# Reordered merge of gathered neighbour rows in the GpSimd max-aggregation loop

A Trainium2 kernel in raw Bass, reviewed for correctness before it was run.

## The reference

~~~python
import numpy as np
import jax
import jax.numpy as jnp
def _softmax(x, axis=-1):
    return jax.nn.softmax(x, axis=axis)
def _gelu(x):
    return jax.nn.gelu(x, approximate=True)
def _silu(x):
    return jax.nn.silu(x)
def _sigmoid(x):
    return jax.nn.sigmoid(x)
def _layernorm(x, axis=-1, eps=1e-5):
    m = jnp.mean(x, axis=axis, keepdims=True)
    v = jnp.var(x, axis=axis, keepdims=True)
    return (x - m) / jnp.sqrt(v + eps)
def _scatter_add(tgt, idx, src, axis=0):
    return tgt.at[idx].add(src)
def _segment_sum(src, seg, n):
    return jax.ops.segment_sum(src, seg, n)
kernel_name = 'mk_adj_preln_d4_adj_128_148598'
def setup_inputs(seed: int = 0):
    np.random.seed(seed)
    _w = jnp.asarray
    def _rec_inputs():
        import jax
        import jax.numpy as jnp
        _gk = jax.random.key(seed)
        x = -0.000929 + 1 * jax.random.normal(jax.random.fold_in(_gk, 1), (8, 2048, 128), jnp.float32)
        _a = jax.random.bernoulli(jax.random.fold_in(_gk, 2), 0.00390625, (8, 2048, 2048))
        adj = _a.astype(jnp.int32)
        return x, adj
    x, adj = _rec_inputs()
    def _L0_gnn_setup():
        import jax, jax.numpy as jnp
        import numpy as np
        ALPHA = 0.2
        NEG = -9000000000000000.0
        key = jax.random.key(seed)
        ks = jax.random.split(key, 6)
        B, N, F, H, D = (16, 512, 128, 8, 32)
        x = jax.random.normal(ks[0], (B, N, F), dtype=jnp.float32)
        adj = jax.random.randint(ks[1], (B, N, N), 0, 2, dtype=jnp.int32)
        W1 = jax.random.normal(ks[2], (H, F, D), dtype=jnp.float32) * (1.414 * (6.0 / (F + D)) ** 0.5)
        a1 = jax.random.normal(ks[3], (H, 2 * D), dtype=jnp.float32) * 0.2
        W2 = jax.random.normal(ks[4], (H * D, F), dtype=jnp.float32) * (1.414 * (6.0 / (H * D + F)) ** 0.5)
        a2 = jax.random.normal(ks[5], (2 * F,), dtype=jnp.float32) * 0.2
        return {'x': x, 'adj': adj, 'W1': W1, 'a1': a1, 'W2': W2, 'a2': a2}
    _L0_gnn_all = _L0_gnn_setup()
    _L0_gnn_in = {k: v for k, v in _L0_gnn_all.items() if k in ('W1', 'a1', 'W2', 'a2', )}
    del _L0_gnn_all
    def _L1_gnn_setup():
        import jax, jax.numpy as jnp
        import numpy as np
        IN_F = 128
        OUT_F = 128
        EPS = 1e-05
        NEG = -1e+30
        key = jax.random.key(seed)
        ks = jax.random.split(key, 8)
        B, N = (2, 1024)
        h = jax.random.normal(ks[0], (B, N, IN_F), dtype=jnp.float32)
        adj = jax.random.randint(ks[1], (B, N, N), 0, 2, dtype=jnp.int32)
        s = (6.0 / (IN_F + OUT_F)) ** 0.5
        W_self = jax.random.uniform(ks[2], (IN_F, OUT_F), jnp.float32, -s, s)
        W_neigh = jax.random.uniform(ks[3], (IN_F, OUT_F), jnp.float32, -s, s)
        b_self = jnp.zeros((OUT_F,), jnp.float32)
        b_neigh = jnp.zeros((OUT_F,), jnp.float32)
        gamma = jnp.ones((OUT_F,), jnp.float32)
        beta = jnp.zeros((OUT_F,), jnp.float32)
        return {'h': h, 'adj': adj, 'W_self': W_self, 'b_self': b_self, 'W_neigh': W_neigh, 'b_neigh': b_neigh, 'gamma': gamma, 'beta': beta}
    _L1_gnn_all = _L1_gnn_setup()
    _L1_gnn_in = {k: v for k, v in _L1_gnn_all.items() if k in ('W_self', 'b_self', 'W_neigh', 'b_neigh', 'gamma', 'beta', )}
    del _L1_gnn_all
    def _L2_gnn_setup():
        import jax, jax.numpy as jnp
        import numpy as np
        B, N, IN_DIM, OUT_DIM, HEADS = (8, 2048, 128, 128, 4)
        HEAD_DIM = OUT_DIM // HEADS
        NEG_BIG = -9000000000000000.0
        key = jax.random.key(seed)
        k1, k2, k3, k4 = jax.random.split(key, 4)
        h = jax.random.normal(k1, (B, N, IN_DIM), dtype=jnp.float32)
        A = jax.random.randint(k2, (B, N, N), 0, 2, dtype=jnp.int32)
        w_bound = (6.0 / (IN_DIM + OUT_DIM)) ** 0.5
        W = jax.random.uniform(k3, (IN_DIM, OUT_DIM), minval=-w_bound, maxval=w_bound, dtype=jnp.float32)
        a_bound = (6.0 / (2 * HEAD_DIM + 1)) ** 0.5
        a = jax.random.uniform(k4, (2 * HEAD_DIM, 1), minval=-a_bound, maxval=a_bound, dtype=jnp.float32)
        return {'h': h, 'A': A, 'W': W, 'a': a}
    _L2_gnn_all = _L2_gnn_setup()
    _L2_gnn_in = {k: v for k, v in _L2_gnn_all.items() if k in ('W', 'a', )}
    del _L2_gnn_all
    def _L3_gnn_setup():
        import jax, jax.numpy as jnp
        import numpy as np
        BATCH, SEQ, D_IN, D_OUT = (32, 1024, 128, 128)
        NEG_SLOPE = 0.1
        key = jax.random.key(seed)
        k1, k2, k3, k4 = jax.random.split(key, 4)
        nodes = jax.random.normal(k1, (BATCH, SEQ, D_IN), dtype=jnp.float32)
        adjacent = jax.random.randint(k2, (BATCH, SEQ, SEQ), 0, 2, dtype=jnp.int32)
        W = jax.random.normal(k3, (D_IN, D_OUT), dtype=jnp.float32) / np.sqrt(D_IN)
        B = jax.random.normal(k4, (D_IN, D_OUT), dtype=jnp.float32) / np.sqrt(D_IN)
        return {'nodes': nodes, 'adjacent': adjacent, 'W': W, 'B': B}
    _L3_gnn_all = _L3_gnn_setup()
    _L3_gnn_in = {k: v for k, v in _L3_gnn_all.items() if k in ('W', 'B', )}
    del _L3_gnn_all
    return {
        "x": x,
        "adj": adj,
        "L0_gnn_W1": _L0_gnn_in["W1"],
        "L0_gnn_a1": _L0_gnn_in["a1"],
        "L0_gnn_W2": _L0_gnn_in["W2"],
        "L0_gnn_a2": _L0_gnn_in["a2"],
        "L1_gnn_W_self": _L1_gnn_in["W_self"],
        "L1_gnn_b_self": _L1_gnn_in["b_self"],
        "L1_gnn_W_neigh": _L1_gnn_in["W_neigh"],
        "L1_gnn_b_neigh": _L1_gnn_in["b_neigh"],
        "L1_gnn_gamma": _L1_gnn_in["gamma"],
        "L1_gnn_beta": _L1_gnn_in["beta"],
        "L2_gnn_W": _L2_gnn_in["W"],
        "L2_gnn_a": _L2_gnn_in["a"],
        "L3_gnn_W": _L3_gnn_in["W"],
        "L3_gnn_B": _L3_gnn_in["B"],
    }
def reference(x, adj, L0_gnn_W1, L0_gnn_a1, L0_gnn_W2, L0_gnn_a2, L1_gnn_W_self, L1_gnn_b_self, L1_gnn_W_neigh, L1_gnn_b_neigh, L1_gnn_gamma, L1_gnn_beta, L2_gnn_W, L2_gnn_a, L3_gnn_W, L3_gnn_B):
    import jax
    import jax.numpy as jnp
    def _L0_gnn_ref(x, adj, W1, a1, W2, a2):
        import jax, jax.numpy as jnp
        import numpy as np
        ALPHA = 0.2
        NEG = -9000000000000000.0
        mask = adj > 0
        h = jnp.einsum('bnf,hfd->bhnd', x, W1)
        D = h.shape[-1]
        f1 = jnp.einsum('bhnd,hd->bhn', h, a1[:, :D])
        f2 = jnp.einsum('bhnd,hd->bhn', h, a1[:, D:])
        e = jax.nn.leaky_relu(f1[..., :, None] + f2[..., None, :], ALPHA)
        e = jnp.where(mask[:, None, :, :], e, NEG)
        att = jax.nn.softmax(e, axis=-1)
        hp = jnp.einsum('bhij,bhjd->bhid', att, h)
        hp = jax.nn.elu(hp)
        B, H, N, Dh = hp.shape
        xc = hp.transpose(0, 2, 1, 3).reshape(B, N, H * Dh)
        h2 = jnp.einsum('bnk,kc->bnc', xc, W2)
        C = h2.shape[-1]
        g1 = jnp.einsum('bnc,c->bn', h2, a2[:C])
        g2 = jnp.einsum('bnc,c->bn', h2, a2[C:])
        e2 = jax.nn.leaky_relu(g1[:, :, None] + g2[:, None, :], ALPHA)
        e2 = jnp.where(mask, e2, NEG)
        att2 = jax.nn.softmax(e2, axis=-1)
        hp2 = jnp.einsum('bij,bjc->bic', att2, h2)
        return jax.nn.elu(hp2) + x
    def _L1_gnn_ref(h, adj, W_self, b_self, W_neigh, b_neigh, gamma, beta):
        import jax, jax.numpy as jnp
        import numpy as np
        IN_F = 128
        OUT_F = 128
        EPS = 1e-05
        NEG = -1e+30
        dtype = h.dtype
        N = adj.shape[-1]
        eye = jnp.eye(N, dtype=dtype)
        adj_ns = adj.astype(dtype) * (1.0 - eye)
        mask = adj_ns > 0
        cand = jnp.where(mask[..., None], h[:, None, :, :], jnp.asarray(NEG, dtype))
        mx = cand.max(axis=2)
        has_neigh = mask.any(axis=-1, keepdims=True)
        neigh_agg = jnp.where(has_neigh, mx, h)
        self_feat = jnp.einsum('bnf,fo->bno', h, W_self) + b_self
        neigh_feat = jnp.einsum('bnf,fo->bno', neigh_agg, W_neigh) + b_neigh
        out = self_feat + neigh_feat
        mu = out.mean(axis=-1, keepdims=True)
        var = out.var(axis=-1, keepdims=True)
        out = (out - mu) * jax.lax.rsqrt(var + EPS) * gamma + beta
        return jax.nn.relu(out)
    def _L2_gnn_ref(h, A, W, a):
        import jax, jax.numpy as jnp
        import numpy as np
        B, N, IN_DIM, OUT_DIM, HEADS = (8, 2048, 128, 128, 4)
        HEAD_DIM = OUT_DIM // HEADS
        NEG_BIG = -9000000000000000.0
        batch, n, _ = h.shape
        Wh = (h @ W).reshape(batch, n, HEADS, HEAD_DIM).transpose(2, 0, 1, 3)
        Wh1 = Wh @ a[:HEAD_DIM, :]
        Wh2 = Wh @ a[HEAD_DIM:, :]
        e = Wh1 + jnp.swapaxes(Wh2, 2, 3)
        e = jnp.where(e > 0, e, 0.2 * e)
        e = jnp.where(A[None] > 0, e, NEG_BIG)
        attn = jax.nn.softmax(e, axis=-1)
        h_prime = attn @ Wh
        h_prime = h_prime.transpose(1, 2, 0, 3).reshape(batch, n, OUT_DIM)
        return h_prime
    def _L3_gnn_ref(nodes, adjacent, W, B):
        import jax, jax.numpy as jnp
        import numpy as np
        BATCH, SEQ, D_IN, D_OUT = (32, 1024, 128, 128)
        NEG_SLOPE = 0.1
        mask = (adjacent != 0).astype(nodes.dtype)
        counts = mask.sum(axis=1)
        pooled = jnp.einsum('boi,bod->bid', mask, nodes)
        pooled = jnp.where(counts[..., None] > 0, pooled / jnp.maximum(counts, 1.0)[..., None], jnp.zeros((), dtype=nodes.dtype))
        updated = nodes @ B + pooled @ W
        return jax.nn.leaky_relu(updated, negative_slope=NEG_SLOPE)
    h = jnp.maximum(_layernorm(x, axis=-1), 0.0)
    x = x + _L0_gnn_ref(h, adj, L0_gnn_W1, L0_gnn_a1, L0_gnn_W2, L0_gnn_a2)
    h = jnp.maximum(_layernorm(x, axis=-1), 0.0)
    x = x + _L1_gnn_ref(h, adj, L1_gnn_W_self, L1_gnn_b_self, L1_gnn_W_neigh, L1_gnn_b_neigh, L1_gnn_gamma, L1_gnn_beta)
    h = jnp.maximum(_layernorm(x, axis=-1), 0.0)
    x = x + _L2_gnn_ref(h, adj, L2_gnn_W, L2_gnn_a)
    h = jnp.maximum(_layernorm(x, axis=-1), 0.0)
    x = x + _L3_gnn_ref(h, adj, L3_gnn_W, L3_gnn_B)
    return x
_drawn_inputs = setup_inputs
def setup_inputs(seed=0):
    import zlib
    import numpy as np
    out = dict(_drawn_inputs(seed))
    spreads = {'L1_gnn_b_self': (0.0, 0.731),
     'L1_gnn_b_neigh': (0.0, 0.7),
     'L1_gnn_gamma': (1.0, 0.2),
     'L1_gnn_beta': (0.0, 0.378)}
    factors = {'L2_gnn_a': 2.821}
    for name, (base, spread) in spreads.items():
        noise = np.random.default_rng([zlib.crc32(name.encode()), seed]).standard_normal(out[name].shape)
        drawn = base * np.exp(spread * noise) if base else spread * noise
        out[name] = jnp.asarray(drawn.astype(out[name].dtype))
    for name, factor in factors.items():
        out[name] = (out[name] * factor).astype(out[name].dtype)
    return out
~~~

## The kernel before

This version passed the check below.

Parts that the change does not touch are left out, as marked.

~~~python
from contextlib import ExitStack
import concourse.bass as bass
from concourse import mybir
ALU = mybir.AluOpType
ACT = mybir.ActivationFunctionType
AX = mybir.AxisListType.X
F8 = mybir.dt.float8e4
F32, BF16, F16 = mybir.dt.float32, mybir.dt.bfloat16, mybir.dt.float16
U8, I8, U32, I32 = mybir.dt.uint8, mybir.dt.int8, mybir.dt.uint32, mybir.dt.int32
P = 128
EPS = 1e-5
SLOPE = 0.2
SLOPE3 = 0.1
GQ, GD = 40.0, 10.0
KEYS = 8
ONE8 = 56
NEG8 = 184
NO_SIGN = 0x7F7F7F7F
RING = 8
LOADS = 14
class Layer:
    def __init__(self, name, H, D, KB):
# ... lines 23 to 28 left out
def build(nc, x, adj, W1, a1, W2, a2, Wself, bself, Wneigh, bneigh, gamma, beta, WC, aC, W3, B3, out):
    B, N, F = x.shape
    T = N // P
    LA = Layer("gat_heads", W1.shape[0], W1.shape[2], 1)
    LB = Layer("gat_out", 1, F, W1.shape[0] * W1.shape[2] // P)
    LC = Layer("gat_mid", 4, WC.shape[1] // 4, 1)
    HIDDEN = LA.H * LA.D
    KW = N + KEYS
    SP3 = 3 * F + 2
    ROUNDS = B * T * N // KEYS
    SHARE = 2 * T // LA.H
    LIST_ALL, LIST_LA, LIST_LC = (0, 4), (0, 2), (LA.H + 1, 3)
    LIST_LB, LIST_L3 = LA.H, T - 1
    END_AT = 2
    EXP_AT = 5
    SPLIT_AT = (6, 10, 13)
    ROUND_AT = (10, 13, T - 1)
    assert LIST_LC[0] + LC.H // 2 * LIST_LC[1] == LIST_L3 and LA.H // 2 * LIST_ALL[1] == T
    with ExitStack() as ctx:
        def sb(name, shape, dt=F32):
            return ctx.enter_context(nc.sbuf_tensor(name, shape, dt))
        def sem(name):
            return ctx.enter_context(nc.semaphore(name))
        A = sb("A", [P, T, N], U8)
        AT = sb("AT", [P, T, N], U8)
        X = sb("X", [P, T, F])
# ... lines 55 to 57 left out
        Agg = sb("Agg", [P, T, F])
        best = sb("best", [P, KEYS, F])
        G = sb("G", [P, KEYS, F])
        idx = sb("idx", [P, 2, KEYS], U32)
        key = sb("key", [P, KW], F16)
        Zs = sb("Zs", [P, T * 2 * LA.C])[:, :]
# ... lines 64 to 111 left out
        base = sb("base", [1, 1])
        keys8 = sb("keys8", [P, KEYS])
        found_idx = sb("found_idx", [P, KEYS], U32)
        stage_i32 = Rb[:, :, :].bitcast(I32)
        xc = xcbuf[:, :].rearrange("p (t c) -> p t c", t=T)
# ... lines 117 to 120 left out
        Y = xcbuf[:, 0:T * F].rearrange("p (t f) -> p t f", t=T)
# ... lines 122 to 124 left out
        free_P = {LA: 2 * T, LB: 4, LC: 2 * T}
        marks = [half[:, k * (N // 4):(k + 1) * (N // 4)].bitcast(I32)
                 for half in (Hn2[:, :, :].rearrange("p t f -> p (t f)"), Pbuf[:, 0, :]) for k in range(4)]
        V = {L: [buffer[:, :, :].rearrange("p t f -> p (t f)").bitcast(BF16)[:, 0:T * 2 * L.G].rearrange("p (t x) -> p t x", t=T)
                 for buffer in pair] for L, pair in ((LA, (X2, Hn)), (LC, (X, Hn)))}
# ... lines 130 to 132 left out
        ps = ctx.enter_context(nc.psum_tensor("ps", [P, 8, 512], F32))
        psb = ps[:, :, :].rearrange("p b c -> p (b c)").bitcast(BF16).rearrange("p (b c) -> p b c", b=4)
        table = nc.dram_tensor("table", [N + 1, F], F32, kind="Internal").ap()
        x1 = nc.dram_tensor("x1", [B, P, T * F], F32, kind="Internal").ap()
        h1 = nc.dram_tensor("h1", [B, P, T * F], F32, kind="Internal").ap()
        bytes_A = nc.dram_tensor("bytes_A", [B * T, P, N], U8, kind="Internal").ap()
        bytes_AT = nc.dram_tensor("bytes_AT", [B * T, P, N], U8, kind="Internal").ap()
        lists = nc.dram_tensor("lists", [ROUNDS + 2, P, KEYS], U32, kind="Internal").ap()
        h0 = nc.dram_tensor("h0", [P, T * F], F32, kind="Internal").ap()
        rrows = nc.dram_tensor("rrows", [3, 8, N], F32, kind="Internal").ap()
        w_in = sem("w_in")
        w_fold = sem("w_fold")
        cchain = sem("cchain")
        consts = sem("consts")
        ready = sem("ready")
        settled = sem("settled")
        zero_in = sem("zero_in")
        x_in = sem("x_in")
        x1_out = sem("x1_out")
        bytes_out = sem("bytes_out")
        x1_in = sem("x1_in")
        A_in = sem("A_in")
        h0_out = sem("h0_out")
        h0_in = sem("h0_in")
        AT_in = sem("AT_in")
        adj_in = [sem("adj_in0"), sem("adj_in1")]
        cast_done = sem("cast_done")
        bf_done = sem("bf_done")
        at_ps = sem("at_ps")
        at_done = sem("at_done")
        dg_done = sem("dg_done")
        deg_ps = sem("deg_ps")
        cum_ps = sem("cum_ps")
        lv = sem("lv")
        ln = [dict(root=sem(f"ln{k}_root"), st=sem(f"ln{k}_stats"), v=sem(f"ln{k}_chain"), h=sem(f"ln{k}_done")) for k in range(5)]
        S = {L: {k: sem(f"{L.name}_{k}") for k in (
            "T",
            "hT",
            "W",
            "ev",
            "row",
            "v",
            "hs",
            "hsc",
            "cb",
            "exp",
            "rst",
            "rin0", "rin1",
            "p",
            "pe",
            "sg",
            "sv",
            "sa",
            "e",
            "pv",
        )} for L in (LA, LB, LC)}
        tab_in = sem("tab_in")
        keyed = sem("keyed")
        found = sem("found")
        removed = sem("removed")
        idx_ready = sem("idx_ready")
        list_in = sem("list_in")
        idx_in = [sem("idx_in0"), sem("idx_in1")]
        got = [sem(f"got{s}") for s in range(KEYS)]
        merged = sem("merged")
        tree = sem("tree")
        maxima = sem("maxima")
        M = {m: {k: sem(f"{m}_{k}") for k in ("T", "hT", "W", "ev", "y")} for m in ("sage", "pool")}
        part = sem("part")
        rest_done = sem("rest_done")
        ones3 = sem("ones3")
        pool_ps = sem("pool_ps")
        pool_v = sem("pool_v")
        x_done = sem("x_done")
        out_done = sem("out_done")
        LN_CHAIN, LV_CHAIN, POOL_CHAIN, MERGE, TREE = 7, 12, 4, 6, 10
        PREP_CHAIN, EXPS, PAIRS = 9, 4, T // 2
        POST = {LA: 11, LB: 9, LC: 9}
        MINNED = {LA: 9, LB: 6}
        SPLITS, ROUNDED = 4, 3
        def plain(eng):
            eng.wait_ge(ready, 1)
        def settle(eng):
            eng.sem_inc(settled, 1)
        class Chain:
            def __init__(self, eng, s, start, total):
                self.eng, self.s, self.start, self.total, self.n = eng, s, start, total, 0
            def __call__(self, ins):
                self.n += 1
                ins.then_inc(self.s, 1)
                plain(self.eng)
                self.eng.wait_ge(self.s, self.start + self.n)
            def end(self):
                assert self.n == self.total, (self.n, self.total)
        def pipeline(eng, load, heads_of, beside, middle, last_layer):
            load(0, True)
            heads_of(0, True)
            beside(0, None)
            if B > 1:
                load(1, False)
                heads_of(1, False)
            if B > 2:
                with eng.Fori(0, B - 2) as b:
                    beside(b + 1, b)
                    middle(b, False)
                    last_layer(b, b + 2, False)
                    heads_of(b + 2, False)
            if B > 1:
                beside(B - 1, B - 2)
                middle(B - 2, False)
                last_layer(B - 2, None, False)
            beside(None, B - 1)
            middle(B - 1, True)
            last_layer(B - 1, None, True)
        block = ctx.enter_context(nc.Block())
        @block.sync
        def _(sp):
            loads = (
                (Wf[LA]["cat"][:, 0, 0:HIDDEN].rearrange("p (h d) -> p h d", h=LA.H), W1.rearrange("h f d -> f h d")),
                (Wf[LB]["cat"][:, :, 0:F], W2.rearrange("(k p) c -> p k c", p=P)),
                (Wf[LC]["cat"][:, 0, 0:F], WC),
                (Wsn[:, 0, :], Wself), (Wsn[:, 1, :], Wneigh), (W3s[:, 0, :], B3), (W3s[:, 1, :], W3),
                (rowsb[:, 0, :], bself.partition_broadcast(P)), (rowsb[:, 1, :], bneigh.partition_broadcast(P)),
                (rowsb[:, 2, :], gamma.partition_broadcast(P)), (rowsb[:, 3, :], beta.partition_broadcast(P)),
                (Pbuf[:, 0, 0:2 * HIDDEN], a1.rearrange("h d -> (h d)").partition_broadcast(P)),
                (Pbuf[:, 1, 0:2 * F], a2.partition_broadcast(P)),
                (Pbuf[:, 1, 512:512 + 2 * LC.D], aC.rearrange("d o -> (d o)").partition_broadcast(P)),
            )
            assert len(loads) == LOADS
            for dst, src in loads:
                sp.dma_start(dst, src).then_inc(w_in, 16)
            sp.wait_ge(ready, 1)
            sp.dma_start(table[0:1, :], zero_row[:, :]).then_inc(zero_in, 16)
            sp.wait_ge(zero_in, 16)
            def of(array, n):
                return array[bass.ds(n, 1)].rearrange("o p c -> (o p) c")
            def tile_of(buffer, t):
                return buffer[:, bass.ds(t, 1), :].rearrange("p o c -> p (o c)")
            def flat(buffer):
                return buffer[:, :, :].rearrange("p t f -> p (t f)")
            def exponentials(L, li, b):
                s = S[L]
                plain(sp)
                sp.wait_ge(s["exp"], b * EXPS + EXPS)
                sp.dma_start(rrows[li, 0:L.H, :].rearrange("h (t p) -> (h t) p", p=P), turned[0:L.H * T, :]).then_inc(s["rst"], 16)
                plain(sp)
                sp.wait_ge(s["rst"], b * 16 + 16)
                settle(sp)
            def head_rows(L, li, b, h, u):
                s = S[L]
                plain(sp)
# ... lines 284 to 307 left out
            def heads_of(b, alone):
# ... lines 309 to 318 left out
                plain(sp)
                sp.wait_ge(lv, b * LV_CHAIN + LV_CHAIN)
                settle(sp)
                def spill(hh):
# ... lines 323 to 338 left out
                sp.dma_start(flat(Hn), h0).then_inc(h0_in, 16)
                if not alone:
                    restore(b, b)
            def beside(b, other):
# ... lines 343 to 346 left out
                sp.dma_start(Rb[:, 0, :], rrows[1, 0, :].partition_broadcast(P)).then_inc(S[LB]["rin0"], 16)
                if other is not None:
                    store_lists(b, LIST_LB)
                plain(sp)
                sp.wait_ge(ln[1]["h"], b * T + T)
                sp.dma_start(of(h1, b), flat(Hn)).then_inc(x1_out, 16)
                sp.dma_start(of(x1, b), flat(X)).then_inc(x1_out, 16)
                if other is not None:
                    plain(sp)
                    sp.wait_ge(maxima, b)
# ... lines 357 to 370 left out
            def middle(b, alone):
# ... lines 372 to 376 left out
                for pair in range(LC.H // 2):
                    for u in range(2):
                        if not alone:
                            head_lists((b + 1, *LIST_LC), pair, u)
                        if pair < LC.H // 2 - 1:
                            head_rows(LC, 2, b, pair * 2 + u + 2, u)
                plain(sp)
                sp.wait_ge(S[LC]["pe"], b * (LC.H * T) + LC.H * T + free_P[LC])
                settle(sp)
                with sp.Fori(0, T) as t:
                    sp.dma_start(tile_of(AT, t), of(bytes_A, b * T + t)).then_inc(A_in, 16)
            def last_layer(b, following, alone):
                if following is not None:
                    plain(sp)
                    sp.wait_ge(S[LC]["pe"], b * (LC.H * T) + LC.H * T + free_P[LC])
                    settle(sp)
                    load(following, False)
                plain(sp)
                sp.wait_ge(x_done, b + 1)
                sp.dma_start(out[bass.ds(b, 1)].rearrange("o (t p) f -> p (o t) f", p=P), X2[:, :, :]).then_inc(out_done, 16)
            sp.sem_inc(out_done, 16)
            pipeline(sp, load, heads_of, beside, middle, last_layer)
            sp.wait_ge(out_done, B * 16 + 16)
        @block.gpsimd
        def _(pool):
            built = [0]
            def c(ins):
                built[0] += 1
                ins.then_inc(cchain, 1)
                pool.wait_ge(cchain, built[0])
            c(pool.memset(ones[:, :], 1.0))
            c(pool.memset(shiftq[:, :], GQ))
            c(pool.memset(shiftd[:, :], GD))
            c(pool.memset(eps[:, :], EPS))
            c(pool.memset(zero_row[:, :], 0.0))
            c(pool.memset(base[:, :], 0.0))
            c(pool.affine_select(out=ident[:, :], in_=ones[:, :], compare_op=ALU.is_equal, fill=0.0, base=0,
                                 pattern=[[-1, P]], channel_multiplier=1))
            c(pool.affine_select(out=before[:, :], in_=ones[0:T, 0:T + 1], compare_op=ALU.is_gt, fill=0.0, base=0,
                                 pattern=[[1, T + 1]], channel_multiplier=-1))
            c(pool.tensor_copy(identb[:, :], ident[:, :]))
            c(pool.affine_select(out=offdiag[:, :], in_=ones[:, :], compare_op=ALU.not_equal, fill=0.0, base=0,
                                 pattern=[[-1, P]], channel_multiplier=1))
            numbers = Rb[:, 0, :].bitcast(I32)
            c(pool.iota(numbers, [[1, N]], base=1, channel_multiplier=0))
            c(pool.tensor_copy(iota[:, :], numbers))
            c(pool.iota(tmpi[:, :], [[P, T]], base=1, channel_multiplier=1))
            pool.tensor_copy(selfidx[:, :], tmpi[:, :]).then_inc(consts, 1)
            def greater(v, a, b):
                v(pool.tensor_tensor(b, b, a, ALU.subtract))
                settle(pool)
                v(pool.tensor_scalar(b, b, 3.0e38, 0.0, ALU.min, ALU.max))
                v(pool.tensor_tensor(a, a, b, ALU.add))
            def fetch(r, slot):
                plain(pool)
                pool.wait_ge(list_in, r * 16 + 32)
                pool.dma_start(idx[:, slot, :], lists[bass.ds(r, 1)].rearrange("o p k -> (o p) k")).then_inc(idx_in[slot], 16)
            def rows_of(fetched, slot, dst):
                plain(pool)
                pool.wait_ge(idx_in[slot], fetched * 16)
                settle(pool)
                for k in range(KEYS):
                    pool.indirect_dma_start(
                        out=dst[:, k, :], out_offset=None, in_=table,
                        in_offset=bass.IndirectOffsetOnAxis(ap=idx[:, slot, k:k + 1], axis=0)).then_inc(got[k], 16)
            def number(b, t):
                return pool.value_load(cum[0:1, bass.ds(b * (T + 1) + t, 1)], min_val=0, max_val=ROUNDS)
            def tile(b, t, last):
                lo, hi = number(b, t), number(b, t + 1)
                fetch(lo if last else lo + 1, 1)
                rows_of(b * T + t + 1, 0, best)
                if last:
                    plain(pool)
                    pool.wait_ge(idx_in[1], lo * 16 + 16)
                pool.sem_inc(merged, MERGE)
                with pool.Fori(lo + 1, hi) as r:
                    if last:
                        fetch(r, 1)
                    rows_of(r + 1 if last else r, 1, G)
                    v = Chain(pool, merged, r * MERGE, MERGE)
                    for half in range(2):
                        plain(pool)
                        for k in range(half * KEYS // 2, (half + 1) * KEYS // 2):
                            pool.wait_ge(got[k], r * 16 + 16)
                        if half == 1 and not last:
                            fetch(r + 1, 1)
                        part = slice(half * KEYS // 2, (half + 1) * KEYS // 2)
                        greater(v, best[:, part, :], G[:, part, :])
                    v.end()
                    settle(pool)
                if not last:
                    fetch(hi, 0)
                v = Chain(pool, tree, (b * T + t) * TREE, TREE)
                for width in (4, 2, 1):
                    greater(v, best[:, 0:width, :], best[:, width:2 * width, :])
                settle(pool)
                v(pool.tensor_copy(Agg[:, bass.ds(t, 1), :].rearrange("p o f -> p (o f)"), best[:, 0, :]))
                v.end()
                if not last:
                    plain(pool)
                    pool.wait_ge(idx_in[1], hi * 16)
                settle(pool)
            def gather(b):
                plain(pool)
                pool.wait_ge(tab_in, b * 16 + 16)
                settle(pool)
                fetch(number(b, 0), 0)
                with pool.Fori(0, T - 1) as t:
                    tile(b, t, False)
                tile(b, T - 1, True)
                pool.sem_inc(maxima, 1)
            gather(0)
            if B > 1:
                with pool.Fori(0, B - 1) as b:
                    plain(pool)
                    pool.wait_ge(M["sage"]["T"], b * T + T)
                    gather(b + 1)
        @block.scalar
        def _(act):
            def norm(k, b, src, dst, func):
                plain(act)
                act.wait_ge(ln[k]["v"], b * LN_CHAIN + 5)
                act.activation(small[:, 4, :], small[:, 4, :], ACT.Sqrt, bias=eps[:, 0:1], scale=1.0 / F).then_inc(ln[k]["root"], 1)
                plain(act)
                act.wait_ge(ln[k]["v"], (b + 1) * LN_CHAIN)
                with act.Fori(0, T) as t:
                    act.activation(dst[:, bass.ds(t, 1), :], src[:, bass.ds(t, 1), :], func,
                                   bias=small[:, 1, bass.ds(t, 1)], scale=small[:, 0, bass.ds(t, 1)]).then_inc(ln[k]["h"], 1)
            def prepare(L, b):
                s = S[L]
                groups = T // L.group
                for g in range(groups):
                    plain(act)
                    act.wait_ge(s["T"], b * groups + (g + 1))
                    act.activation(Pflat[:, g * 512:(g + 1) * 512], ps[:, g % 2, :], ACT.Copy).then_inc(s["hT"], 1)
                plain(act)
                act.wait_ge(s["v"], b * PREP_CHAIN + 6)
                act.activation(Rc[:, 0:L.H * T].rearrange("p (h t) -> p t h", t=T), f2c[:, :, L.H:2 * L.H],
                               ACT.Exp, bias=shiftq[:, 0:1], scale=1.0).then_inc(s["exp"], 1)
                act.activation(q[:, :, 0:L.H], f2c[:, :, 0:L.H], ACT.Exp, bias=shiftq[:, 0:1], scale=1 - SLOPE).then_inc(s["exp"], 1)
                act.activation(d[:, :, 0:L.H], f2c[:, :, 0:L.H], ACT.Exp, bias=shiftd[:, 0:1], scale=SLOPE).then_inc(s["exp"], 1)
                plain(act)
                act.wait_ge(s["row"], b + 1)
                act.activation(turned[0:L.H * T, :], ps[0:L.H * T, 4, 0:P], ACT.Copy).then_inc(s["exp"], 1)
                plain(act)
                act.wait_ge(s["hs"], b + 1)
                act.activation(hsum[:, 0:L.H * L.C], ps[:, 6, 0:L.H * L.C], ACT.Copy).then_inc(s["hsc"], 1)
            def elu_exp(L, n, h):
                plain(act)
                act.wait_ge(S[L]["pv"], n * POST[L] + MINNED[L] + 2 * POST[L])
                E = xc[:, :, h * L.D:(h + 1) * L.D] if L is LA and isinstance(h, int) else \
                    xc[:, :, bass.ds(h * L.D, L.D)] if L is LA else xcbuf[:, T * F:2 * T * F]
                act.activation(E, E, ACT.Exp).then_inc(S[L]["e"], 1)
            def rounded(L, m, u, k):
                s = S[L]
                plain(act)
                act.wait_ge(s["sv"], m * SPLITS + k + 2)
                if k == 0:
                    act.wait_ge(s["pe"], m * T + T)
                v = V[L][u].rearrange("p t (g s c) -> p t g s c", g=2, s=3)[:, :, :, k, :]
                act.activation(v, Zs.rearrange("p (t g c) -> p t g c", t=T, g=2), ACT.Copy).then_inc(s["sa"], 1)
            def signs(L, b, h, u, following, ended):
                s, n = S[L], b * L.H + h
                hs = slice(h, h + 1) if isinstance(h, int) else bass.ds(h, 1)
                plain(act)
                act.wait_ge(s[f"rin{u}"], b * (L.H // 2 * 16) + (h - u) * 8 + 16)
                for jb in range(T):
                    plain(act)
                    act.wait_ge(s["pe"], n * T + (jb + 1 + 2 * T - RING))
                    act.activation(marks[(u * T + jb) % RING].bitcast(I8), Rb[:, u, :], ACT.Sign,
                                   bias=q[:, jb, hs], scale=-1.0).then_inc(s["sg"], 1)
                    if jb == EXP_AT and ended and L is LA:
                        elu_exp(LA, n - 1, h - 1)
                    if following:
# ... lines 551 to 553 left out
            def heads(L, b):
# ... lines 555 to 562 left out
                if L is LA:
                    elu_exp(LA, b * LA.H + LA.H - 1, LA.H - 1)
            def sage_operands(b, part):
                s = M["sage"]
                for p in part:
                    plain(act)
                    act.wait_ge(s["T"], b * T + (p * 2 + 2))
# ... lines 570 to 572 left out
            def operands(m, b, results, following=None):
                with act.Fori(0, T // 2) as tt:
                    if following is not None:
                        cast(following, tt)
                    for u in range(2):
# ... lines 578 to 609 left out
            def heads_of(b, alone):
                norm(0, b, X, Hn, ACT.Relu)
                prepare(LA, b)
                plain(act)
                act.wait_ge(lv, b * LV_CHAIN + LV_CHAIN)
                settle(act)
                plain(act)
                act.wait_ge(h0_out, b * 16 + 16)
                if not (alone or (isinstance(b, int) and b == 1)):
                    act.wait_ge(out_done, b * 16)
                settle(act)
                heads(LA, b)
            def beside(b, other):
                if b is not None:
                    prepare(LB, b)
                if other is not None:
                    sage_operands(other, range(T // 4))
                if b is not None:
                    elu_exp(LB, b, 0)
                if other is not None:
                    sage_operands(other, range(T // 4, T // 2))
                if b is not None:
                    norm(1, b, X, Hn, ACT.Relu)
                if other is not None:
                    norm(4, other, Y, Y, ACT.Identity)
                    norm(2, other, X2, Hn2, ACT.Relu)
# ... lines 636 to 642 left out
            def last_layer(b, following, alone):
                norm(3, b, X2, Hn2, ACT.Relu)
                plain(act)
                act.wait_ge(ln[3]["h"], b * T + T)
                act.activation(PS3[:, :, 0:F], Hn2[:, :, :], ACT.Copy).then_inc(part, 1)
                for k in (1, 2):
                    plain(act)
                    act.wait_ge(rest_done, b * 2 + k)
                    act.activation(PS3[:, :, k * F:(k + 1) * F], rest, ACT.Copy).then_inc(part, 1)
                if not alone:
                    store_lists(b + 1, LIST_L3)
                plain(act)
                act.wait_ge(part, b * 3 + 3)
                operands("pool", b, True, following)
            act.sem_inc(cast_done, 2)
# ... lines 658 to 667 left out
        def _(dve):
# ... lines 669 to 676 left out
            def deviations(k, b):
                plain(dve)
                dve.wait_ge(ln[k]["st"], (b + 1) * T)
                v = Chain(dve, ln[k]["v"], b * LN_CHAIN, LN_CHAIN)
                mean_e, m2_e, mean_o, m2_o = (stats[:, :, i] for i in (1, 2, 4, 5))
                v(dve.tensor_tensor(small[:, 2, :], mean_e, mean_o, ALU.add))
# ... lines 683 to 739 left out
            def split(L, m, h, u, k):
# ... lines 741 to 744 left out
                if k == 0:
                    hs = slice(h, h + 1) if isinstance(h, int) else bass.ds(h, 1)
                    w = WH(L)[:, :, hs, :].rearrange("p t o c -> p t (o c)")
                    dve.tensor_tensor(z[:, :, 0, :], w, q[:, :, hs].broadcast_to([P, T, C]), ALU.mult).then_inc(s["sv"], 1)
# ... lines 749 to 764 left out
            def finish_head(L, h, hn, lone):
# ... lines 766 to 784 left out
                v(dve.tensor_tensor(o, o, rden[:, :].rearrange("p (t o) -> p t o", o=1).broadcast_to([P, T, D]), ALU.mult))
                at = slice(h * D, (h + 1) * D) if isinstance(h, int) else bass.ds(h * D, D)
                if L is LC:
                    v(dve.tensor_tensor(X2[:, :, at], X2[:, :, at], o, ALU.add))
                else:
                    E = xc[:, :, at]
# ... lines 791 to 796 left out
            def finish(L, hn, lone, between):
# ... lines 798 to 803 left out
                Z = Pflat[:, 0:T * C]
                E = xcbuf[:, T * F:2 * T * F].rearrange("p (t c) -> p t c", c=L.D)
# ... lines 806 to 858 left out
            def list_tiles(b, tiles, begin):
                parts = [part for t in tiles for part in list_tile(b, t)]
                return [(begin + k * (T - 1 - begin) // (len(parts) - 1), part) for k, part in enumerate(parts)]
            def list_tile(b, t):
                lo = []
# ... lines 864 to 903 left out
            for L, av in ((LA, Pbuf[:, 0, 0:2 * HIDDEN].rearrange("p (h e d) -> p h e d", h=LA.H, e=2)),
# ... lines 905 to 907 left out
                for k in range(L.KB):
                    for e, dst in ((0, w["f1"]), (1, w["f2"])):
                        wv = w["cat"][:, k, 0:L.H * L.D].rearrange("p (h d) -> p h d", h=L.H)
                        pv = prod[:, 0:L.H * L.D].rearrange("p (h d) -> p h d", h=L.H)
                        vec = av[:, :, e, :] if L is not LC else av[:, 0:1, e, :].broadcast_to([P, L.H, L.D])
                        f(dve.tensor_tensor(pv, wv, vec, ALU.mult))
                        f(dve.tensor_reduce(dst[:, k, :], pv, AX, ALU.add))
# ... lines 915 to 924 left out
            dve.sem_inc(M["sage"]["ev"], 2)
            dve.sem_inc(pool_v, 2 * POOL_CHAIN)
            dve.memset(keys8[:, :], 0.0).then_inc(ready, 1)
            dve.wait_ge(ready, 1)
# ... lines 929 to 944 left out
            def heads_of(b, alone):
                plain(dve)
                dve.wait_ge(x_in, (b + 1) * T * 16)
                statistics(0, b, X)
                v = Chain(dve, lv, b * LV_CHAIN, LV_CHAIN)
                plain(dve)
                dve.wait_ge(dg_done, (b + 1) * T)
# ... lines 952 to 958 left out
                v(dve.tensor_reduce(mdeg[:, 0:1], ps[0:T, 6, 0:P], AX, ALU.max))
                v(dve.tensor_scalar(mdegi[:, 0:1], mdeg[:, 0:1], float(KEYS - 1), None, ALU.add))
                v(dve.tensor_scalar(mdegi[:, 1:2], mdegi[:, 0:1], 3, None, ALU.arith_shift_right))
                v(dve.tensor_scalar(mdeg[:, 1:2], mdegi[:, 1:2], 2.0, None, ALU.max))
# ... lines 963 to 968 left out
                v.end()
                if not (alone or (isinstance(b, int) and b == 1)):
                    plain(dve)
                    dve.wait_ge(out_done, b * 16)
# ... lines 973 to 978 left out
            def beside(b, other):
# ... lines 980 to 983 left out
                else:
                    prepare(LB, b)
                    weigh(LB, 0, (b + 1) * 16, slice(0, 1), b,
                          () if other is None else list(zip((3, 5, 7), list_tile(b, LIST_LB))))
                    finish(LB, b, lone, products)
                    statistics(1, b, X)
                if other is not None:
                    plain(dve)
                    dve.wait_ge(M["sage"]["ev"], other * T + (T + 2))
# ... lines 993 to 1015 left out
            def last_layer(b, following, alone):
                statistics(3, b, X2)
                dve.memset(PS3[:, :, 3 * F:SP3], 1.0).then_inc(ones3, 1)
                plain(dve)
                dve.wait_ge(part, b * 3 + 1)
                dve.tensor_tensor(rest, Hn2[:, :, :], PS3[:, :, 0:F], ALU.subtract).then_inc(rest_done, 1)
                plain(dve)
                dve.wait_ge(part, b * 3 + 2)
                dve.tensor_tensor(rest, rest, PS3[:, :, F:2 * F], ALU.subtract).then_inc(rest_done, 1)
                if not alone:
                    for work in list_tile(b + 1, LIST_L3):
                        work()
                with dve.Fori(0, T // 2) as tt:
                    for u in range(2):
                        n = b * T + tt * 2 + u
                        plain(dve)
                        dve.wait_ge(pool_ps, n + 1)
                        v = Chain(dve, pool_v, (n + 2) * POOL_CHAIN, POOL_CHAIN)
                        v(dve.tensor_scalar(count[:, u, :], ps[:, 4 + u, 3 * F:3 * F + 1], 1.0, None, ALU.max))
                        v(dve.reciprocal(count[:, u, :], count[:, u, :]))
                        v(dve.tensor_reduce(pooled[:, u, :], ps[:, 4 + u, 0:3 * F].rearrange("p (k f) -> p f k", k=3), AX, ALU.add))
                        v(dve.tensor_scalar(pooled[:, u, :], pooled[:, u, :], count[:, u, :], None, ALU.mult))
                        v.end()
                    if following is not None:
                        take(following, tt)
                v = Chain(dve, M["pool"]["y"], b, 1)
# ... lines 1042 to 1047 left out
        def _(pe):
            def prepare(L, b, source, arrived, alone=False):
                s, w = S[L], Wf[L]
                W = L.H * L.D + 2 * L.H
# ... lines 1052 to 1122 left out
            def sums(L, hn):
                s = S[L]
                for jb in range(T):
# ... lines 1126 to 1128 left out
                    for i in range(T):
                        c0 = i % L.per_bank * L.width
                        ins = pe.matmul(ps[:, i // L.per_bank, c0:c0 + L.width], tiles_P[jb % free_P[LB]][:, i * P:(i + 1) * P], rhs,
                                        start=(jb == 0 and i % L.per_bank == 0), stop=(jb == T - 1), skip_group_check=True)
                    ins.then_inc(s["pe"], 1)
            def head(L, hn, u):
# ... lines 1135 to 1137 left out
                for jb in range(T):
                    k = u * T + jb
                    v = V[L][u][:, jb, :]
                    greater = marks[k % RING].bitcast(F8)
                    plain(pe)
                    pe.wait_ge(s["p"], hn * T + (jb + 1))
                    settle(pe)
                    for i in range(T):
                        if jb == 0 and i % (T // 2) == 0:
                            plain(pe)
                            pe.wait_ge(s["pv"], (hn + 1) * POST[L] + (1 + i // (T // 2)))
                            settle(pe)
                        at = slice(i * P, (i + 1) * P)
                        both = ps[:, i // 2, i % 2 * 256:i % 2 * 256 + 256].rearrange("p (g x) -> p g x", g=2)
                        first = jb == 0 and i % 2 == 0
                        pe.matmul(both[:, :, 0:G], greater[:, at], v.rearrange("p (g x) -> p g x", g=2),
                                  start=first, stop=False, skip_group_check=True)
                        ins = pe.matmul(both[:, 0, 0:G], A8[:, jb, at], v[:, 0:G], start=False, stop=jb == T - 1, skip_group_check=True)
# ... lines 1156 to 1163 left out
            def square(m, b, weights, following=None):
                s = M[m]
                for tt in range(T // 2):
                    if m == "pool":
                        for u in range(2):
                            n = b * T + tt * 2 + u
                            plain(pe)
                            pe.wait_ge(pool_v, n * POOL_CHAIN + POOL_CHAIN)
                            settle(pe)
                            for k in range(T):
# ... lines 1174 to 1176 left out
                            ins.then_inc(pool_ps, 1)
                        if following is not None:
                            transposed(following, tt, 0)
                    for u in range(2):
# ... lines 1181 to 1183 left out
                        if m == "pool":
                            pe.wait_ge(pool_v, (n + 3) * POOL_CHAIN)
                        pe.transpose(ps[:, u, 0:P], Hn2[:, tt * 2 + u, :], ident[:, :])
                        sec = pooled[:, u, :] if m == "pool" else Agg[:, tt * 2 + u, :]
                        pe.transpose(ps[:, u, P:2 * P], sec, ident[:, :]).then_inc(s["T"], 1)
                    if following is not None:
                        transposed(following, tt, 1)
                    for u in range(2):
# ... lines 1192 to 1216 left out
            def heads_of(b, alone):
# ... lines 1218 to 1222 left out
                plain(pe)
                pe.wait_ge(lv, b * LV_CHAIN + 9)
                settle(pe)
                pe.matmul(ps[0:1, 5, 0:T + 1], mdeg[:, 1:2], before[:, :], start=True, stop=True).then_inc(cum_ps, 1)
                heads(LA, b)
            def beside(b, other):
# ... lines 1229 to 1234 left out
                sums(LB, b)
                if other is not None:
                    plain(pe)
                    pe.wait_ge(S[LB]["hsc"], b + 1)
# ... lines 1239 to 1242 left out
            def last_layer(b, following, alone):
                plain(pe)
                pe.wait_ge(part, (b + 1) * 3)
                pe.wait_ge(ones3, b + 1)
                pe.wait_ge(A_in, (b + 1) * (T * 16))
                square("pool", b, W3s, following)
            pipeline(pe, load, heads_of, beside, middle, last_layer)
_INS = ["x", "adj", "L0_gnn_W1", "L0_gnn_a1", "L0_gnn_W2", "L0_gnn_a2", "L1_gnn_W_self", "L1_gnn_b_self", "L1_gnn_W_neigh",
        "L1_gnn_b_neigh", "L1_gnn_gamma", "L1_gnn_beta", "L2_gnn_W", "L2_gnn_a", "L3_gnn_W", "L3_gnn_B"]
def kernel(**inputs):
# ... lines 1253 to 1257 left out
    for name in _INS:
        a = np.ascontiguousarray(inputs[name])
        arrays["in_" + name] = a
        args.append(nc.dram_tensor("in_" + name, a.shape, mybir.dt.from_np(a.dtype), kind="ExternalInput").ap())
    out = nc.dram_tensor("out", inputs["x"].shape, F32, kind="ExternalOutput").ap()
# ... lines 1263 to 1266 left out
~~~

## The change

Each round after a tile's first gathers eight neighbour rows per node into `G`, and these are merged into the running maxima in `best`. The new order first folds the upper half of `best` into its lower half, which needs no row of the current round and can run while `G` is still arriving. It then merges the lower half of `G` and copies the upper half of `G` into `best` for the next round to fold. A round now takes seven chained instructions, so `MERGE` becomes 7.

~~~diff
--- before.py
+++ after.py
@@ -204,9 +204,9 @@
         pool_ps = sem("pool_ps")
         pool_v = sem("pool_v")
         x_done = sem("x_done")
         out_done = sem("out_done")
-        LN_CHAIN, LV_CHAIN, POOL_CHAIN, MERGE, TREE = 7, 12, 4, 6, 10
+        LN_CHAIN, LV_CHAIN, POOL_CHAIN, MERGE, TREE = 7, 12, 4, 7, 10
         PREP_CHAIN, EXPS, PAIRS = 9, 4, T // 2
         POST = {LA: 11, LB: 9, LC: 9}
         MINNED = {LA: 9, LB: 6}
         SPLITS, ROUNDED = 4, 3
@@ -453,16 +453,24 @@
                     if last:
                         fetch(r, 1)
                     rows_of(r + 1 if last else r, 1, G)
                     v = Chain(pool, merged, r * MERGE, MERGE)
-                    for half in range(2):
-                        plain(pool)
-                        for k in range(half * KEYS // 2, (half + 1) * KEYS // 2):
-                            pool.wait_ge(got[k], r * 16 + 16)
-                        if half == 1 and not last:
-                            fetch(r + 1, 1)
-                        part = slice(half * KEYS // 2, (half + 1) * KEYS // 2)
-                        greater(v, best[:, part, :], G[:, part, :])
+                    low, high = slice(0, KEYS // 2), slice(KEYS // 2, KEYS)
+                    plain(pool)
+                    for k in range(KEYS):
+                        pool.wait_ge(got[k], r * 16)
+                    greater(v, best[:, low, :], best[:, high, :])
+                    plain(pool)
+                    for k in range(KEYS // 2):
+                        pool.wait_ge(got[k], r * 16 + 16)
+                    greater(v, best[:, low, :], G[:, low, :])
+                    plain(pool)
+                    for k in range(KEYS // 2, KEYS):
+                        pool.wait_ge(got[k], r * 16 + 16)
+                    if not last:
+                        fetch(r + 1, 1)
+                    settle(pool)
+                    v(pool.tensor_copy(best[:, high, :], G[:, high, :]))
                     v.end()
                     settle(pool)
                 if not last:
                     fetch(hi, 0)
~~~

## The check

The check is the build for the chip, then a run in the instruction-level simulator with its race detector on. The run must end, and the outputs must be finite and agree with the reference within bounds. The ways it can end:

A. it passes
B. a data race: two accesses to the same memory (SBUF, PSUM or DRAM) that nothing orders, a PSUM bank conflict among them
C. a semaphore race: a wait that different increments can meet, or an increment or clear that is not ordered with a wait and can change what the wait sees
D. deadlock or hang: instructions wait on each other for ever, whether the build finds the cycle, the simulator stops, or the run times out
E. NaN or inf turns up in an output or on the way
F. wrong values: finite, but they differ from the reference by more than the check allows
G. a read of memory that was never written or still holds another tile's data, or an access out of bounds
H. the build refuses the kernel: no space, an operand or instruction that the hardware rules do not allow, or a check of the builder such as low-precision accumulation
I. the chip stops the program with an error

## The review, before the run

The change is confined to `tile` on GpSimd, so the review follows `best`, `G`, `idx`, `merged` and `got[k]`.

**Arithmetic.** After a round, `best[low]` holds the maximum of old low, old high and `G` low, and `best[high]` holds `G` high. The tree over widths 4, 2, 1 then covers all eight slots, so no row is lost. `greater` destroys its second operand. `best[high]` is rewritten by the copy and `G[low]` by the next gather, so that is harmless. Rounding of `a + (b - a)` changes only slightly.

**Chain counts.** Two calls of `greater` give 3 + 3 and the copy gives 1, so 7 equals `MERGE`. The first round of a tile has no merge and is paid for by `pool.sem_inc(merged, MERGE)`. Hence the start value `r * MERGE` holds on every trip. `TREE` is untouched: 3·3 + 1 = 10.

**`idx` slot 1.** `fetch(r + 1, 1)` overwrites the offsets that the gathers of round r read. It still comes after all eight waits at `r * 16 + 16`, four before the second `greater` and four after it. Safe.

**Reuse of `G`.** The next `rows_of(..., G)` is issued after `v` has waited for the copy. Safe. Reuse of `best` by the next tile follows `v.end()` of the tree. Safe.

**Form.** The copy is same shape and same dtype, SBUF to SBUF, and is preceded by `settle(pool)` like the copy in the tree. No PSUM is involved.

**`got[k]`, the least trusted place.** The new wait is `pool.wait_ge(got[k], r * 16)`, and it is meant to say that the rows in `best` have landed. On entry to a tile every earlier round has been waited for, so `got[k]` is exactly `16 * lo`. Then:

- `rows_of(b * T + t + 1, 0, best)` issues a gather into `best[:, k, :]` with +16 on `got[k]`.
- Inside the first trip, r = lo + 1, `rows_of(..., 1, G)` issues a gather into `G[:, k, :]`, also +16 on the same `got[k]`.
- Between the two, in a tile with `last=False`, Pool waits on `idx_in[1]`, which concerns the index list. Nothing waits for the first gather.
- The wait then asks for `16 * (lo + 1)` while the two gathers can raise the count to `16 * (lo + 2)`.

With lo = 0 the wait is for 16 while 32 are on their way. The `G` gather alone, or part of each, can reach 16. The wait therefore does not identify the `best` gather.

The Trainium skill's page "DMA: Bandwidth & Descriptors" states this hazard: two DMAs in flight on one semaphore can fill each other's count, and being on the same queue does not order their completion.

The old code never relied on the intermediate value. Its first wait on each `got[k]` was `r * 16 + 16`, the full total of both gathers, which covered `best` and `G` together. `dve.tensor_scalar(mdeg[:, 1:2], mdegi[:, 1:2], 2.0, None, ALU.max)` gives every tile at least two rounds, so that trip always happens.

On later trips, `r * 16` was already reached and waited for in the previous trip, so the new wait adds nothing there. The faulty trip is the first one of every tile with `last=False`, starting with tile 0 of batch 0.

**Consequence.** `greater(v, best[:, low, :], best[:, high, :])` reads and writes `best` without a sound order after the gather. A data race lies behind the semaphore fault. The wait comes first in program order, and its ambiguity is a property of the semaphore, so the detector should name that first. If the simulator treats one queue's completions as ordered, the values would be right and the run would pass. The code's habit of one semaphore per slot (`got`, `idx_in`, `adj_in`, `rin0`/`rin1`) speaks against relying on that.

No count goes missing, so a hang is unlikely.

A 9%, B 20%, C 65%, D 1%, E 1%, F 2%, G 1%, H 1%, I 0%.

Forecast: C

## The result

The version failed with a semaphore race.

~~~text
SemaphoreRace: Pool (I-2350) waits for semaphore $213 got0 >= 16, which can be met by Pool (I-2288) (incremented it to 16) and also by Pool (I-2323) (incremented it to 32): on hardware the wait may pass after either.
~~~

## The repair

A later version passed the same check. Against the failing version:

~~~diff
--- before.py
+++ after.py
@@ -425,45 +425,45 @@
             def greater(v, a, b):
                 v(pool.tensor_tensor(b, b, a, ALU.subtract))
                 settle(pool)
                 v(pool.tensor_scalar(b, b, 3.0e38, 0.0, ALU.min, ALU.max))
                 v(pool.tensor_tensor(a, a, b, ALU.add))
             def fetch(r, slot):
                 plain(pool)
                 pool.wait_ge(list_in, r * 16 + 32)
                 pool.dma_start(idx[:, slot, :], lists[bass.ds(r, 1)].rearrange("o p k -> (o p) k")).then_inc(idx_in[slot], 16)
-            def rows_of(fetched, slot, dst):
+            def rows_of(fetched, slot, dst, r=None):
                 plain(pool)
                 pool.wait_ge(idx_in[slot], fetched * 16)
                 settle(pool)
                 for k in range(KEYS):
+                    if r is not None:
+                        plain(pool)
+                        pool.wait_ge(got[k], r * 16)
                     pool.indirect_dma_start(
                         out=dst[:, k, :], out_offset=None, in_=table,
                         in_offset=bass.IndirectOffsetOnAxis(ap=idx[:, slot, k:k + 1], axis=0)).then_inc(got[k], 16)
             def number(b, t):
                 return pool.value_load(cum[0:1, bass.ds(b * (T + 1) + t, 1)], min_val=0, max_val=ROUNDS)
             def tile(b, t, last):
                 lo, hi = number(b, t), number(b, t + 1)
                 fetch(lo if last else lo + 1, 1)
                 rows_of(b * T + t + 1, 0, best)
                 if last:
                     plain(pool)
                     pool.wait_ge(idx_in[1], lo * 16 + 16)
                 pool.sem_inc(merged, MERGE)
                 with pool.Fori(lo + 1, hi) as r:
                     if last:
                         fetch(r, 1)
-                    rows_of(r + 1 if last else r, 1, G)
+                    rows_of(r + 1 if last else r, 1, G, r)
                     v = Chain(pool, merged, r * MERGE, MERGE)
                     low, high = slice(0, KEYS // 2), slice(KEYS // 2, KEYS)
-                    plain(pool)
-                    for k in range(KEYS):
-                        pool.wait_ge(got[k], r * 16)
                     greater(v, best[:, low, :], best[:, high, :])
                     plain(pool)
                     for k in range(KEYS // 2):
                         pool.wait_ge(got[k], r * 16 + 16)
                     greater(v, best[:, low, :], G[:, low, :])
                     plain(pool)
                     for k in range(KEYS // 2, KEYS):
                         pool.wait_ge(got[k], r * 16 + 16)
                     if not last:
~~~

## Which parts matter

Each of these was run through the same check:

- only the part of the repair at lines 434 to 434 (from `def rows_of(fetched, slot, dst):`) of the failing version: failed with a semaphore race, as before
- the repair without its part at lines 439 to 439 (from `pool.indirect_dma_start(`) of the failing version: failed with a data race ("RaceCondition: Single-core race (core 0) / READ(best) without proper synchronization with prior op WRITE(best) that updates got4 to 16, but this READ only waited on got4 >= 0. The prior op is SDMA packets on SWDGE queue 0 (qPoolDynamic) engines 0,1,2,3,4,5,6,7,8,9,10,11,12,13,14,15 (#6 on engine 0). / Prior Instruction I-2300 :  PL DMACopy out=[dt.float32@best_set+512:[[1024, 128], [1, 128]]] in=[dt.float32@table_set:[[128, 2049], [1, 128]], dt.uint32@idx_set+4:[[16, 128], [1, 1]], R[Pool_last_index_2298]] queue=qPoolDynamic mode=Copy oob_is_err=True cce")
- the repair without its part at lines 455 to 460 (from `rows_of(r + 1 if last else r, 1, G)`) of the failing version: failed with a semaphore race, as before

## Why

**The fault.** The failing version adds a wait at the head of each merge: `for k in range(KEYS):` with `pool.wait_ge(got[k], r * 16)`. It is there to show that the rows in `best` have landed before `greater(v, best[:, low, :], best[:, high, :])` reads them. It stands after `rows_of(r + 1 if last else r, 1, G)`, which has already issued a second gather on the same `got[k]`.

**The count.** In the first tile `lo` is 0 and `got[0]` starts at 0.

- `rows_of(b * T + t + 1, 0, best)` issues the gather into `best[:, 0, :]`, which raises `got[0]` to 16.
- The loop starts at r = lo + 1 = 1, and `rows_of(..., 1, G)` issues the gather into `G[:, 0, :]`, which raises it to 32.
- No line between the two waits for the first gather. The wait on `idx_in[1]` concerns only the index list.
- The new wait then asks for `got[0]` >= 1 · 16 = 16.

Two increments of 16 are in flight and the wait asks for 16, so either gather can meet it. The message says exactly this: `got0 >= 16` can be met by I-2288 (to 16) and by I-2323 (to 32). By the count, these are the gathers into `best` and into `G`.

The same arithmetic holds with 16 · lo added for the first trip of every tile with `last=False`. On later trips `r * 16` is the total that the previous trip already waited for, so nothing is ambiguous there.

The version before the change had the same two gathers in flight on one semaphore. Its first wait was `r * 16 + 16`, the sum of both, which only both together can reach.

**The repair.** `rows_of` gains `r=None`. When `r` is given, it runs `pool.wait_ge(got[k], r * 16)` before the gather into `G[:, k, :]` is issued. On a tile's first trip only the gather into `best[:, k, :]` can raise `got[k]` to `r * 16` at that moment, so the wait has one meaning; on later trips that value has already been waited for. Pool passes all eight such waits before the first `greater`, so all of `best` is covered.

This is a cure: the second increment now exists only after the first has been seen. The price is that the first trip's gather into slot k of `G` no longer overlaps the gather into slot k of `best`.

**What the partial runs show.**

- The signature alone changes nothing: the same semaphore race.
- Without the wait inside `rows_of`, the old wait is gone and nothing replaces it. The check reports a data race, a READ of `best` that had waited only for `got4 >= 0`. The wait is therefore needed and was not mere caution.
- Without the part at the call, `r` is never passed, the new wait stays inactive and the old one remains: the same semaphore race.

The part at the call both passes `r` and deletes the old wait, and no run separates the two. Whether the old wait, left in behind the new one, would still be reported is not run.

`MERGE` = 7, the order of the folds and the final copy are unchanged in the passing version, so none of them had to be altered to cure the fault, though the new order is what made an earlier wait for `best` necessary.

The evidence does not say what values the failing version would have produced. Separate semaphores for `best` and `G` would be another remedy; not run.

## On a chip

Yes, it can do harm on a chip: the wait may pass on increments from the `G` gather, so the first fold may read stale rows of `best`, or a late gather may overwrite a folded result, giving wrong maxima without an error. The Trainium skill's page "DMA: Bandwidth & Descriptors" says that two DMAs in flight on one semaphore fill each other's count, reports stale data on trn2 from this in one test program, and says that one queue does not order completions. How often this kernel would be hit is not shown.

## The review in hindsight

The review named the cause and the letter. The deciding step was to list what had been issued on `got[k]` before the new wait and compare totals: "With lo = 0 the wait is for 16 while 32 are on their way." The tool message carries the same numbers. It also separated the old wait at `r * 16 + 16`, the sum of both gathers, from the new one, and limited the fault to the first trip of each tile with `last=False`.

One step was loose. It cited "The code's habit of one semaphore per slot (`got`, `idx_in`, `adj_in`, `rin0`/`rin1`)" as a reason not to rely on ordered completions. `got` does not fit that list: it has one semaphore per `k`, but `best[:, k, :]` and `G[:, k, :]` share it, and that sharing is what makes a wait for `r * 16` after both gathers ambiguous.

A data race on `best` was reported in the partial run that had no wait on `got[k]` between the gather into `best` and the first fold; for the failing version itself the check printed the semaphore race alone.

## What to carry to other kernels

When a change adds an earlier wait on a semaphore that several DMAs increment, list every DMA issued on it before that wait and not yet waited for. If their total, added to the count already waited for, exceeds the awaited value, and that value was not already waited for, the wait does not say which DMA finished, unless the DMAs beyond it were issued only after the earlier ones were known to have landed. A wait for the full sum does not have this ambiguity. For a wait on one transfer alone, check that any other DMA on that semaphore that can be in flight when the wait is reached was issued only after that transfer was known to have landed, and check the first trip of a loop apart, since a preamble may have left a transfer in flight.
